# A change to a kernel

A Trainium2 kernel in raw Bass. Each change is traced through the code before it is run; then its result is given, and at the end why.

## The inputs

From the reference program:

~~~python
kernel_name = 'mk_gnn_resnorm_d1_gnn_r32_1c1727'
_drawn_inputs = setup_inputs
def setup_inputs(seed: int=0):
    np.random.seed(seed)
    _w = jnp.asarray
    def _rec_inputs():
        import jax
        import jax.numpy as jnp
        _gk = jax.random.key(seed)
        x = -0.001812 + 1 * jax.random.normal(jax.random.fold_in(_gk, 1), (3125, 32), jnp.float32)
        _s = jax.random.randint(jax.random.fold_in(_gk, 2), (25000,), 0, 3125, jnp.int32)
        _d = jax.random.randint(jax.random.fold_in(_gk, 3), (25000,), 0, 3125, jnp.int32)
        _loop = jnp.arange(3125, dtype=jnp.int32)
        src = jnp.concatenate([_s, _d, _loop])
        dst = jnp.concatenate([_d, _s, _loop])
        _o = jnp.argsort(dst, stable=True)
        src = src[_o]
        dst = dst[_o]
        edge_attr_10 = jax.random.uniform(jax.random.fold_in(_gk, 12), (53125, 10), jnp.float32, 0.0, 0.999998)
        edge_attr_3 = 0.00158508 + 0.999651 * jax.random.normal(jax.random.fold_in(_gk, 13), (53125, 3), jnp.float32)
        edge_weight = jax.random.uniform(jax.random.fold_in(_gk, 14), (53125,), jnp.float32, 0.0, 0.999997)
        return (x, src, dst, edge_attr_10, edge_attr_3, edge_weight)
    x, src, dst, edge_attr_10, edge_attr_3, edge_weight = _rec_inputs()
    def _L0_gnn_setup():
        import jax, jax.numpy as jnp
        import numpy as np
        SQRT3 = 3.0 ** 0.5
        def _mlp(emb, w1, w2):
            h = jax.nn.relu(emb @ w1 / jnp.sqrt(jnp.float32(w1.shape[0])))
            return h @ w2 / jnp.sqrt(jnp.float32(w2.shape[0]))
        key = jax.random.key(seed)
        ks = jax.random.split(key, 10)
        N, E = (10000, 5000)
        x = jax.random.normal(ks[0], (N, 32), jnp.float32)
        edge_src = jax.random.randint(ks[1], (E,), 0, N)
        edge_dst = jax.random.randint(ks[2], (E,), 0, N)
        edge_vec = jax.random.normal(ks[3], (E, 3), jnp.float32)
        emb = jax.random.uniform(ks[4], (E, 10), jnp.float32)
        norm = jax.random.uniform(ks[5], (E,), jnp.float32)
        fc1_w1 = jax.random.normal(ks[6], (10, 16), jnp.float32)
        fc1_w2 = jax.random.normal(ks[7], (16, 512), jnp.float32)
        fc2_w1 = jax.random.normal(ks[8], (10, 16), jnp.float32)
        fc2_w2 = jax.random.normal(ks[9], (16, 384), jnp.float32)
        return dict(x=x, edge_src=edge_src, edge_dst=edge_dst, edge_vec=edge_vec, emb=emb, norm=norm, num_nodes=N, fc1_w1=fc1_w1, fc1_w2=fc1_w2, fc2_w1=fc2_w1, fc2_w2=fc2_w2)
    _L0_gnn_all = _L0_gnn_setup()
    _L0_gnn_in = {k: v for k, v in _L0_gnn_all.items() if k in ('fc1_w1', 'fc1_w2', 'fc2_w1', 'fc2_w2')}
    del _L0_gnn_all
    return {'x': x, 'src': src, 'dst': dst, 'edge_attr_10': edge_attr_10, 'edge_attr_3': edge_attr_3, 'edge_weight': edge_weight, 'L0_gnn_fc1_w1': _L0_gnn_in['fc1_w1'], 'L0_gnn_fc1_w2': _L0_gnn_in['fc1_w2'], 'L0_gnn_fc2_w1': _L0_gnn_in['fc2_w1'], 'L0_gnn_fc2_w2': _L0_gnn_in['fc2_w2']}
def setup_inputs(seed=0):
    import zlib
    import numpy as np
    out = dict(_drawn_inputs(seed))
    spreads = {}
    factors = {}
    for name, (base, spread) in spreads.items():
        noise = np.random.default_rng([zlib.crc32(name.encode()), seed]).standard_normal(out[name].shape)
        drawn = base * np.exp(spread * noise) if base else spread * noise
        out[name] = jnp.asarray(drawn.astype(out[name].dtype))
    for name, factor in factors.items():
        out[name] = (out[name] * factor).astype(out[name].dtype)
    return out
~~~

## The kernel

This version passes the check below. Parts that the changes do not touch are left out, as marked.

~~~python
import math
from contextlib import ExitStack
import concourse.bass as bass
from concourse import mybir
F32 = mybir.dt.float32
BF16 = mybir.dt.bfloat16
I32 = mybir.dt.int32
ALU = mybir.AluOpType
ACT = mybir.ActivationFunctionType
AX = mybir.AxisListType
N = 3125
E = 53125
D = 32
TE = 128
T = 4
BE = TE * T
NB = -(-E // BE)
EP = NB * BE
TILES = NB * T
WIN = 42
PARTS = 3
OH = 10
P = 125
NT = N // P
OC = 40
HID = 10
SB = 12
SUPERS = -(-NB // SB)
CHUNK = 32 * NT
CA = 16
CB = 4
KP = 5
# ... lines 33 to 38 stand in the diff
def program(nc, xp, xt, src_t, dst_t, dst_rows, base_col, bases_row, emb, vec_t, wgt, w1, w2a, w2b, out):
    ctx = ExitStack()
    with ctx:
        def sb(name, shape, dt=F32):
            return ctx.enter_context(nc.sbuf_tensor(name, shape, dt))
        def sem(name):
            return ctx.enter_context(nc.semaphore(name))
        ident = sb("ident", [128, 128])
# ... lines 47 to 51 left out
        rank_i = sb("rank_i", [KP, WIN, PARTS], I32)
        rank = sb("rank", [KP, WIN, PARTS])
        rank_c = sb("rank_c", [KP, WIN, PARTS])
        rank_high = sb("rank_high", [KP, WIN, PARTS], BF16)
        spread_s = sb("spread_s", [KP, WIN, PARTS])
        spread = sb("spread", [KP, WIN, PARTS], BF16)
        strip_sum = sb("strip_sum", [128, D])
        sel_w = sb("sel_w", [128, 8])
        sel_g = sb("sel_g", [128, 4, 8])
        of_group = sb("of_group", [128, 4])
        of_part = sb("of_part", [128, 4])
        sum_m = sb("sum_m", [128, 4, 8])
        rep_m = sb("rep_m", [128, 4, 16, 8], BF16)
        less = [sb(f"less{n}", [128, 128], BF16) for n in range(2)]
        w_first = sb("w_first", [96, 2, 128], BF16)
        w_f = sb("w_f", [128, 128])
        w_z = sb("w_z", [128, 2, D])
        no_rows = sb("no_rows", [WIN, PARTS, D], BF16)
        place_r = [sb(f"place{n}", [KP, CB * BE], BF16) for n in range(3)]
        src_i = sb("src_i", [128, TILES], I32)
# ... lines 72 to 75 left out
        bases = sb("bases", [1, NB], I32)
# ... lines 77 to 80 left out
        e_dram = nc.dram_tensor("e_dram", (PARTS, NB * HID, BE), BF16, kind="Internal").ap()
# ... lines 82 to 87 left out
        emb_r = [sb(f"emb{n}", [96, BE], BF16) for n in range(3)]
        e_in = sb("e_in", [SB * HID, BE])
        e_rest = sb("e_rest", [SB * HID, BE])
        e_part = sb("e_part", [SB * HID, PARTS, BE], BF16)
# ... lines 92 to 109 left out
        def early(rows, size):
            first = at[0]
            at[0] += size
            assert at[0] <= NB * T * OC
            return late[0:rows, first:first + size]
        xt_s = early(P, NT * D).rearrange("p (m c) -> p m c", m=NT)
        x_rest = early(P, NT * D).rearrange("p (m c) -> p m c", m=NT)
        x_part = early(P, PARTS * NT * D // 2).bitcast(BF16).rearrange("p (m n c) -> p m n c", n=PARTS, m=NT)
        vt = early(128, 3 * TILES).rearrange("p (e k) -> p e k", k=3)
        n2_t = early(128, TILES)
        nrm_t = early(128, TILES)
        inv_t = early(128, TILES)
        tmp_t = early(128, TILES)
        dst_row_i = early(NB, BE).bitcast(I32)
        place_f = early(NB, BE)
        place_sq = early(NB, BE)
        bad = early(NB, BE)
        place_part = early(NB, KP * BE // 2).bitcast(BF16).rearrange("p (n e) -> p n e", n=KP)
# ... lines 128 to 133 stand in the diff
        oh_w = z_s[:, 1:3, :].rearrange("p a e -> p (a e)")[:, 0:T * P].rearrange("p (t m) -> p t m", t=T)
        centre = sb("centre", [128, D])
        xt_n = sb("xt_n", [128, CHUNK])
# ... lines 137 to 139 left out
        ps = ctx.enter_context(nc.psum_tensor("ps", [128, 8, 512], F32))
        f_ps = ps[:, 4, :]
        s2_ps = ps[:, 5, :]
        h1_ps = ps[:, 5, :]
        rows_ps = ps[:, 4, 0:T * D].rearrange("p (t d) -> p t d", t=T)
        h2_ps = ps[:, 6, :]
        v_ps = ps[:, 7, :]
        node_ps = ps[:, 6, 0:WIN]
        oht_ps = ps[0:WIN * PARTS, 6, :]
        ohs_ps = ps[:, 4, T * D:T * D + T * WIN].rearrange("p (t m) -> p t m", t=T)
        turned_ps = ps[:, 7, :]
        last_ps = ps[:, 0, :]
        src_loaded = sem("src_loaded")
# ... lines 153 to 157 left out
        place_loaded = [sem(f"place_loaded{n}") for n in range(3)]
        place_stored = sem("place_stored")
        place_step = sem("place_step")
        spread_ready = sem("spread_ready")
        bases_loaded = sem("bases_loaded")
        weights_loaded = sem("weights_loaded")
        wgt_loaded = sem("wgt_loaded")
        nodes_loaded = sem("nodes_loaded")
        pool_consts = sem("pool_consts")
        zeroed = sem("zeroed")
        acc_zeroed = sem("acc_zeroed")
        setup_step = sem("setup_step")
        consts_ready = sem("consts_ready")
        rep_step = sem("rep_step")
# ... lines 172 to 179 left out
        x_rest_ready = sem("x_rest_ready")
        x_stored = sem("x_stored")
        weights_ready = sem("weights_ready")
        place_ready = sem("place_ready")
        r4_ready = sem("r4_ready")
        gathered = [sem(f"gathered{n}") for n in range(4)]
        rows_final = sem("rows_final")
        dst_gathered = sem("dst_gathered")
# ... lines 188 to 193 stand in the diff
        emb_zeroed = sem("emb_zeroed")
        oht_spread = sem("oht_spread")
# ... lines 196 to 204 left out
        h1_done = sem("h1_done")
        h2_done = sem("h2_done")
# ... lines 207 to 215 left out
        u_ready = sem("u_ready")
# ... lines 217 to 241 left out
        def real(m):
            return 0 <= m < NB
        STEPS = range(-5, NB + 1)
        @block.sync
        def _(sp):
# ... lines 247 to 253 stand in the diff
                if q >= 3:
                    sp.wait_ge(ohs_spread, CB * (q - 2))
                    sp.wait_ge(oht_spread, CB * (q - 2))
# ... lines 257 to 263 stand in the diff
                                 ).then_inc(emb_loaded[m % 3], 16)
            def load_super(q):
                rows = min(SB, NB - SB * q) * HID
                if q >= 1:
                    sp.wait_ge(e_part_ready, PARTS * q)
                sp.dma_start(e_in[0:rows], emb[SB * HID * q:SB * HID * q + rows, :]).then_inc(e_loaded, 16)
            def store_super(q):
                rows = min(SB, NB - SB * q) * HID
                sp.wait_ge(e_part_ready, PARTS * (q + 1))
                sp.dma_start(e_dram[:, SB * HID * q:SB * HID * q + rows, :].rearrange("n r e -> r n e"), e_part[0:rows]
                             ).then_inc(e_stored, 16)
# ... lines 275 to 286 stand in the diff
            sp.wait_ge(place_stored, 16)
            load_places(0)
            sp.wait_ge(x_part_ready, PARTS)
            for top, bottom in STRIPES:
# ... lines 291 to 313 stand in the diff
                if real(i + 5) and i + 5 >= 4:
                    load_window(i + 5)
                if i >= 1 and i % SB == 1 and i // SB + 1 < SUPERS:
# ... lines 317 to 323 stand in the diff
            sp.wait_ge(y_ready, 1)
            first, end = HALVES[0]
            for top, bottom in STRIPES:
                sp.dma_start(out.rearrange("(p m) d -> p m d", p=P)[top:bottom, first:end, :], yn[top:bottom, first:end, :]
                             ).then_inc(stored, 16)
            sp.wait_ge(stored, 64)
        @block.gpsimd
        def _(pool):
            def gather(m, first, end):
                n = m % 4
                if first == 0 and m >= 4:
                    pool.wait_ge(fe_copied, m - 3)
                if first == 0 and m == CA:
                    pool.wait_ge(src_loaded, 32)
                for t in range(first, end):
                    nc.gpsimd.indirect_dma_start(
                        xs_r[n][:, t, :], None, xp, bass.IndirectOffsetOnAxis(src_i[:, m * T + t:m * T + t + 1], axis=0)
                    ).then_inc(gathered[n], 16)
# ... lines 342 to 352 left out
            def rest_of_emb(q, n):
                rows = min(SB, NB - SB * q) * HID
                pool.wait_ge(e_part_ready, PARTS * q + n + 1)
                if n == 0:
                    nc.gpsimd.tensor_tensor(e_rest[0:rows], e_in[0:rows], e_part[0:rows, 0, :], ALU.subtract
                                            ).then_inc(e_rest_ready, 1)
                else:
                    nc.gpsimd.tensor_tensor(e_part[0:rows, 2, :], e_rest[0:rows], e_part[0:rows, 1, :], ALU.subtract
                                            ).then_inc(e_part_ready, 1)
            def later_emb(i):
                if i >= 3 and i % SB == 3 and i // SB + 1 < SUPERS:
                    rest_of_emb(i // SB + 1, 0)
                if i >= 4 and i % SB == 4 and i // SB + 1 < SUPERS:
                    rest_of_emb(i // SB + 1, 1)
            def directions(m):
                fe = fe_r[m % 2]
                r = r4[:, T * m:T * m + T, 1:4].unsqueeze(3).to_broadcast([128, T, 3, 16])
# ... lines 370 to 376 left out
                nc.gpsimd.tensor_tensor(along_r[m % 2][:], fe[:, :, 1:4, 0:16], r, ALU.mult)
                nc.gpsimd.tensor_tensor(fe[:, :, 1:4, 16:32], fe[:, :, 0:1, 0:16].to_broadcast([128, T, 3, 16]), r,
                                        ALU.mult).then_inc(directed, 1)
            nc.gpsimd.memset(no_rows[:], 0.0).then_inc(zeroed, 1)
            nc.gpsimd.memset(ones[:], 1.0).then_inc(pool_consts, 1)
            nc.gpsimd.memset(ident[:], 0.0).then_inc(pool_consts, 1)
            nc.gpsimd.iota(iota_i[:], pattern=[[1, P]], base=0, channel_multiplier=0).then_inc(pool_consts, 1)
            nc.gpsimd.iota(rank_i[:], pattern=[[1, WIN], [0, PARTS]], base=0, channel_multiplier=0).then_inc(pool_consts, 1)
            pool.wait_ge(pool_consts, 4)
            nc.gpsimd.affine_select(out=ident[:], in_=ident[:], compare_op=ALU.not_equal, fill=1.0, base=0,
# ... lines 387 to 402 stand in the diff
                        directions(i + 3)
                    if i == -3:
                        gather(2, 0, T)
                    if real(i + 4) and i + 4 >= 3:
                        gather(i + 4, 0, T)
# ... lines 408 to 430 stand in the diff
                        if real(i + 3):
                            directions(i + 3)
                        later_emb(i)
                        if real(i + 5):
                            gather(i + 5, 3, T)
        @block.scalar
        def _(act):
# ... lines 438 to 450 left out
            def copy_u(k):
# ... lines 452 to 454 left out
                nc.scalar.copy(u_r[k % 2][:], s2_ps).then_inc(u_ready, 1)
# ... lines 456 to 477 left out
            def hidden_1(m):
                act.wait_ge(h1_done, m + 1)
                if m >= 2:
                    act.wait_ge(p_done, m - 1)
                nc.scalar.activation(h1_r[m % 2][:], h1_ps, ACT.Relu, scale=1.0 / math.sqrt(10.0)).then_inc(h1_ready, 1)
            def hidden_2(m):
                act.wait_ge(h2_done, m + 1)
                if m >= 3:
                    act.wait_ge(z_done, m - 2)
                nc.scalar.activation(h2_r[m % 3][:], h2_ps, ACT.Relu, scale=1.0 / math.sqrt(10.0)).then_inc(h2_ready, 1)
            def part_of_emb(q, n):
                rows = min(SB, NB - SB * q) * HID
                if n == 0:
                    act.wait_ge(e_loaded, 16 * (q + 1))
                    if q >= 1:
                        act.wait_ge(e_stored, 16 * q)
                else:
                    act.wait_ge(e_rest_ready, q + 1)
                nc.scalar.copy(e_part[0:rows, n, :], (e_in if n == 0 else e_rest)[0:rows]).then_inc(e_part_ready, 1)
            def later_emb(i):
                if i >= 3 and i % SB == 3 and i // SB + 1 < SUPERS:
                    part_of_emb(i // SB + 1, 0)
                if i >= 4 and i % SB == 4 and i // SB + 1 < SUPERS:
                    part_of_emb(i // SB + 1, 1)
            def part_of_x(n):
                if n == 0:
                    act.wait_ge(xt_loaded, 32)
                else:
                    act.wait_ge(x_rest_ready, n)
                nc.scalar.copy(x_part[:, :, n, :], xt_s if n == 0 else x_rest).then_inc(x_part_ready, 1)
            act.dma_start(dst_row_i, dst_rows).then_inc(dst_rows_loaded, 16)
            act.dma_start(base_i[:], base_col).then_inc(dst_rows_loaded, 16)
            act.dma_start(vt[:, 0:TA, :], vec_t[:, 0:TA, :]).then_inc(vect_loaded, 16)
            act.wait_ge(warm_set, 1)
            nc.scalar.activation(warmed[:], warm[:], ACT.Sqrt)
# ... lines 513 to 533 stand in the diff
                if real(i):
                    part_of_v(i, 0)
                if real(i + 1):
# ... lines 537 to 543 stand in the diff
                    copy_sources(i + 3)
                if real(i + 3):
                    copy_rows(i + 3)
# ... lines 547 to 554 left out
                if real(i - 3):
                    tanhs(i - 3)
                if real(i - 1):
# ... lines 558 to 563 stand in the diff
            nc.scalar.activation(warmed[:], warm[:], ACT.Sqrt)
            for n, (first, end) in enumerate(HALVES):
                act.wait_ge(nodes_turned, n + 1)
                nc.scalar.activation(sq[:, first:end, :], yn[:, first:end, :], ACT.Square).then_inc(squared, 1)
            act.wait_ge(var_ready, 1)
            nc.scalar.activation(st[:, 2, :], st[:, 1, :], ACT.Sqrt).then_inc(std_ready, 1)
            first, end = HALVES[1]
            act.wait_ge(y_ready, 2)
            for top, bottom in STRIPES:
                act.dma_start(out.rearrange("(p m) d -> p m d", p=P)[top:bottom, first:end, :], yn[top:bottom, first:end, :]
                              ).then_inc(stored, 16)
        @block.vector
        def _(dve):
            setup = [0]
            def link(ins):
                setup[0] += 1
                ins.then_inc(setup_step, 1)
                dve.wait_ge(setup_step, setup[0])
# ... lines 582 to 587 stand in the diff
                    dve.wait_ge(vect_loaded if first == 0 else vect_rest_loaded, 16)
                    return nc.vector.tensor_tensor(r4[:, part, 1:4], vt[:, part], vt[:, part], ALU.mult)
                if step == 1:
                    return nc.vector.tensor_reduce(n2_t[:, part], r4[:, part, 1:4], AX.X, ALU.add)
                if step == 2:
                    dve.wait_ge(norm_ready, 1 if first == 0 else 2)
                    return nc.vector.reciprocal(inv_t[:, part], nrm_t[:, part])
                if step == 3:
                    return nc.vector.tensor_tensor(tmp_t[:, part], n2_t[:, part], inv_t[:, part], ALU.mult)
                if step == 4:
                    return nc.vector.tensor_tensor(tmp_t[:, part], tmp_t[:, part], inv_t[:, part], ALU.mult)
                if step == 5:
                    return nc.vector.tensor_scalar(tmp_t[:, part], tmp_t[:, part], -0.5, 1.5, ALU.mult, ALU.add)
                if step == 6:
                    return nc.vector.tensor_tensor(inv_t[:, part], inv_t[:, part], tmp_t[:, part], ALU.mult)
                return nc.vector.tensor_tensor(r4[:, part, 1:4], vt[:, part],
                                               inv_t[:, part].unsqueeze(2).to_broadcast([128, end - first, 3]), ALU.mult)
# ... lines 605 to 607 left out
            for n in range(3):
                last = nc.vector.memset(emb_r[n][:], 0.0)
            last.then_inc(emb_zeroed, 1)
            dve.wait_ge(pool_consts, 5)
            link(nc.vector.tensor_copy(rank[:], rank_i[:]))
            link(nc.vector.tensor_tensor(rank_c[:], rank[:], rank[:], ALU.mult))
            link(nc.vector.tensor_scalar(rank_c[:], rank_c[:], -1.0, 1.0, ALU.mult, ALU.add))
            link(nc.vector.tensor_copy(rank_high[:], rank_c[:]))
            dve.wait_ge(dst_rows_loaded, 32)
            link(nc.vector.tensor_copy(base_f[:], base_i[:]))
# ... lines 618 to 632 stand in the diff
            nc.vector.tensor_copy(misfits[:], ps[0:1, 7, 0:1]).then_inc(misfits_ready, 1)
            link(nc.vector.tensor_tensor(rank_c[:], rank_c[:], rank_high[:], ALU.subtract))
            link(nc.vector.tensor_scalar(spread_s[:], rank[:], ident[0:KP, 0:1], 2.0, ALU.mult, ALU.mult))
            for row in (1, 2):
                link(nc.vector.tensor_scalar(spread_s[:], spread_s[:], ident[0:KP, row:row + 1], None, ALU.subtract))
            link(nc.vector.scalar_tensor_tensor(out=spread_s[:], in0=rank_high[:], scalar=ident[0:KP, 3:4], in1=spread_s[:],
                                                op0=ALU.mult, op1=ALU.add))
            link(nc.vector.scalar_tensor_tensor(out=spread_s[:], in0=rank_c[:], scalar=ident[0:KP, 4:5], in1=spread_s[:],
                                                op0=ALU.mult, op1=ALU.add))
            nc.vector.tensor_copy(spread[:], spread_s[:]).then_inc(spread_ready, 1)
            for step in range(2, 7):
# ... lines 644 to 675 stand in the diff
                nc.vector.memset(acc[:], 0.0).then_inc(acc_zeroed, 1)
                link(nc.vector.tensor_reduce(strip_sum[:], ident[:].rearrange("p (g c) -> p c g", g=4), AX.X, ALU.add))
                nc.vector.tensor_scalar(centre[:], strip_sum[:], -1.0 / D, None, ALU.add).then_inc(consts_ready, 1)
            def products(m):
                dve.wait_ge(g_done, m + 1)
                dve.wait_ge(h1_ready, m + 1)
                nc.vector.tensor_tensor(p_s[:], ps[:, 0:4, :], h1_r[m % 2][:].unsqueeze(1).to_broadcast([128, 4, BE]),
                                        ALU.mult).then_inc(p_done, 1)
            def base_of(k):
                if k == 0:
                    dve.wait_ge(bases_loaded, 16)
                return dve.value_load(bases[0:1, k:k + 1], min_val=0, max_val=N - 1)
            def accumulate(k, base):
# ... lines 689 to 691 left out
                nodes = acc[:, bass.ds(base, WIN)]
                nc.vector.tensor_tensor(nodes, nodes, node_ps, ALU.add).then_inc(acc_done, 1)
            def gated(k):
# ... lines 695 to 698 left out
                nc.vector.tensor_tensor(gates, gates, wgt_s[:, T * k:T * k + T].unsqueeze(2).to_broadcast([128, T, 16]),
                                        ALU.mult).then_inc(weighed, 1)
            def outputs(k):
                dve.wait_ge(weighed, k + 1)
                nc.vector.tensor_tensor(eo_all[:, k, :, 16:OC].rearrange("p t (u k) -> p t k u", k=3), m5_r[k % 2][:],
                                        eo_all[:, k, :, 0:8].unsqueeze(2).to_broadcast([128, T, 3, 8]),
                                        ALU.mult).then_inc(eo_done, 1)
# ... lines 706 to 709 left out
            def products2(k):
                dve.wait_ge(rep_done, k + 1)
                dve.wait_ge(h2_ready, k + 1)
                nc.vector.tensor_tensor(z_s[:], ps[:, 0:4, :], h2_r[k % 3][:].unsqueeze(1).to_broadcast([128, 4, BE]),
                                        ALU.mult).then_inc(z_done, 1)
            def gates(k):
# ... lines 716 to 722 left out
                nc.vector.tensor_tensor(m4[:], e_ps[:, :, 0:1, 16:24].to_broadcast([128, T, 3, 8]), r,
                                        ALU.mult).then_inc(vec_step, 1)
                r = r4[:, T * k:T * k + T, :].unsqueeze(3).to_broadcast([128, T, 4, 16])
                nc.vector.tensor_tensor(m1[:], e_ps[:, :, :, 0:16], r, ALU.mult).then_inc(fin_step, 1)
                dve.wait_ge(vec_step, k + 1)
                nc.vector.tensor_tensor(m5_r[k % 2][:], m4[:], e_ps[:, :, 1:4, 16:24], ALU.add).then_inc(e_free, 1)
            def gate_sums(k):
                dve.wait_ge(fin_step, 2 * k + 1)
                nc.vector.tensor_tensor(m2[:], m1[:, :, 0:2, :], m1[:, :, 2:4, :], ALU.add).then_inc(fin_step, 1)
                dve.wait_ge(fin_step, 2 * k + 2)
                nc.vector.tensor_tensor(gsc[:], m2[:, :, 0, :], m2[:, :, 1, :], ALU.add).then_inc(gsc_done, 1)
            for i in STEPS:
# ... lines 735 to 740 left out
                if real(i - 5):
                    base = base_of(i - 5)
                if real(i - 4):
                    gated(i - 4)
                if real(i - 5):
                    accumulate(i - 5, base)
                if real(i - 3):
                    gate_sums(i - 3)
                if real(i - 4):
# ... lines 750 to 758 stand in the diff
                        ins = directions(step, TA, TILES)
                        if step == 1:
                            ins.then_inc(n2_ready, 1)
                        elif step == 7:
# ... lines 763 to 771 left out
            base = base_of(a)
# ... lines 773 to 775 left out
            accumulate(a, base)
            base = base_of(b)
            accumulate(b, base)
            flag = dve.value_load(misfits[0:1, 0:1], min_val=0, max_val=EP)
            gated(d)
            outputs(d)
            for k in (c, d):
                base = base_of(k)
                accumulate(k, base)
            with dve.If(flag):
# ... lines 786 to 789 left out
                with dve.Fori(0, NB) as i:
# ... lines 791 to 795 left out
                    with dve.Fori(0, NT) as m:
                        nc.vector.tensor_tensor(oh_w, iota[:].unsqueeze(1).to_broadcast([128, T, P]),
                                                dst_w[:].unsqueeze(2).to_broadcast([128, T, P]), ALU.is_equal).then_inc(fb_oh, 1)
                        dve.wait_ge(fb_oh, i * NT + m + 1)
                        nc.vector.tensor_scalar(dst_w[:], dst_w[:], -float(P), None, ALU.add).then_inc(fb_step, 1)
                        dve.wait_ge(fb_mm, i * NT + m + 1)
                        nodes = acc[0:D, bass.ds(m * P, P)]
                        nc.vector.tensor_tensor(nodes, nodes, ps[0:D, 0, 0:P], ALU.add).then_inc(fb_step, 1)
# ... lines 804 to 826 left out
            nc.vector.tensor_scalar(st[:, 1, :], st[:, 5, :], 1.0 / D, EPS, ALU.mult, ALU.add).then_inc(var_ready, 1)
# ... lines 828 to 833 left out
            for first, end in HALVES:
                nc.vector.tensor_tensor(yn[:, first:end, :], yn[:, first:end, :],
                                        st[:, 3, first:end].unsqueeze(2).to_broadcast([128, end - first, D]),
                                        ALU.mult).then_inc(y_ready, 1)
        @block.tensor
        def _(pe):
            def spread_places(m):
# ... lines 841 to 849 left out
                first = m % CB * BE
                nc.tensor.matmul(oht_ps, spread[:].rearrange("p m n -> p (m n)"), place_r[(m // CB) % 3][:, first:first + BE],
                                 start=True, stop=True).then_inc(oht_spread, 1)
            def spread_edges(m):
# ... lines 854 to 862 left out
                first = m % CB * BE
                for t in range(T):
                    last = nc.tensor.matmul(ohs_ps[:, t, :], place_r[(m // CB) % 3][:, first + TE * t:first + TE * t + TE],
                                            spread[:, :, 0], start=True, stop=True)
                last.then_inc(ohs_spread, 1)
            def turn_features(m):
# ... lines 869 to 871 left out
                for t in range(T):
                    last = nc.tensor.transpose(f_ps[:, TE * t:TE * t + TE],
                                               fe_r[m % 2][:, t].rearrange("p g c -> p (g c)"), ident[:])
                last.then_inc(f_turned, 1)
            def sum_1(m):
                pe.wait_ge(p_done, m + 1)
                if m == 0:
                    pe.wait_ge(consts_ready, 1)
                    pe.wait_ge(rep_step, 6)
# ... lines 881 to 886 left out
            def less_part(m, n):
                pe.wait_ge(v_step, 3 * m + n + 1)
                nc.tensor.matmul(v_ps, less[n][:], v_s[:], start=False, stop=True, skip_group_check=True).then_inc(s1_step, 1)
            def sum_2(k):
# ... lines 891 to 897 stand in the diff
                for g in range(4):
                    last = nc.tensor.matmul(s2_ps[32 * g:32 * g + 32], w_z[:, min(g, 1), :], z_s[:, g, :],
# ... lines 900 to 910 left out
            def repeat(k):
                pe.wait_ge(p_done, min(k + 2, NB))
                pe.wait_ge(v_step, 3 * k + 3)
                for g in range(4):
                    last = nc.tensor.matmul(ps[:, g, :], rep_m[32 * g:32 * g + 32, g].rearrange("p j c -> p (j c)"), v_s[32 * g:32 * g + 32],
                                            start=True, stop=True)
                last.then_inc(rep_done, 1)
            def rows(m):
# ... lines 919 to 928 left out
            def turn(k):
                pe.wait_ge(u_ready, k + 1)
# ... lines 931 to 934 left out
                    pe.wait_ge(e_free, k)
                for t in range(T):
# ... lines 937 to 950 stand in the diff
                if m >= 2:
                    pe.wait_ge(z_done, m - 1)
# ... lines 953 to 960 left out
            def keep_warm(n):
                for _ in range(n):
# ... lines 963 to 968 stand in the diff
                                         xt_n[32 * g:32 * g + 32, h * CHUNK // 2:(h + 1) * CHUNK // 2], start=True, stop=False)
            for i in STEPS:
# ... lines 971 to 983 left out
                if real(i + 4):
                    spread_edges(i + 4)
# ... lines 986 to 992 stand in the diff
                if real(i):
                    less_part(i, 0)
# ... lines 995 to 1009 left out
            flag = pe.value_load(misfits[0:1, 0:1], min_val=0, max_val=EP)
# ... lines 1011 to 1027 left out
            for h in range(2):
                for g in range(4):
                    first = g * CHUNK + h * CHUNK // 2
# ... lines 1031 to 1033 left out
def kernel(x, src, dst, edge_attr_10, edge_attr_3, edge_weight,
# ... lines 1035 to 1052 left out
    base = dst_p[::BE]
    w1 = np.zeros((3, 32, 2, 128), w11.dtype)
    w1[:, 0:PARTS * HID, 0] = np.tile(np.repeat(w11, 8, axis=1), (PARTS, 1))
    w1[:, 0:PARTS * HID, 1] = np.tile(np.repeat(w21, 8, axis=1), (PARTS, 1))
    kinds = w12.reshape(16, 4, 16, 8).transpose(1, 2, 0, 3).reshape(4, 16, 128)
    w2a = np.zeros((4, 2, 16, 2, 128), w12.dtype)
# ... lines 1059 to 1062 left out
    w2b = np.zeros((128, 2, 4, 8), w22.dtype)
# ... lines 1064 to 1069 left out
             "emb": padded(edge_attr_10, 0.0).reshape(NB, BE, HID).swapaxes(1, 2).reshape(NB * HID, BE), "vec_t": by_tile(vec_p), "wgt": by_tile(wgt_p),
# ... lines 1071 to 1080 left out
~~~

## The check

Each version is built for the chip and then run in the instruction-level simulator with its race detector on. The run must end, and the outputs must be finite and agree with the reference within bounds. A version can fail by a data race, a semaphore race, a deadlock, NaN or inf, wrong values, a read of memory that it has not written, or a refusal by the build. The simulator fills memory that was never written with NaN and refuses most reads of bytes that still belong to an earlier tile.

## Change 1, to the kernel above

~~~diff
--- before.py
+++ after.py
@@ -33,6 +33,7 @@
 TA = CA * T
 HALVES = ((0, 13), (13, NT))
 FIRST = 8
+WHOLE = 3
 STRIPES = ((0, 112), (112, P))
 SQRT3 = math.sqrt(3.0)
 EPS = 1e-5
@@ -128,6 +129,8 @@
         w1_s = early(96, 2 * 128).rearrange("p (n c) -> p n c", n=2)
         w1_mid = early(96, 128).bitcast(BF16).rearrange("p (n c) -> p n c", n=2)
         w2a_s = early(128, 2 * 128).rearrange("p (n c) -> p n c", n=2)
+        e_whole = early(32 + HID, WHOLE * BE).rearrange("p (b e) -> p b e", b=WHOLE)
+        w_whole = early(32 + HID, 128)
         xd = sb("xd", [128, T, D])
         dst_w = sb("dst_w", [128, T])
         eo_s = z_s[:, 0, 0:T * D].rearrange("p (t d) -> p t d", t=T)
@@ -188,6 +191,7 @@
         window_loaded = [sem(f"window_loaded{n}") for n in range(3)]
         emb_loaded = [sem(f"emb_loaded{n}") for n in range(3)]
         e_loaded = sem("e_loaded")
+        whole_loaded = sem("whole_loaded")
         e_part_ready = sem("e_part_ready")
         e_rest_ready = sem("e_rest_ready")
         e_stored = sem("e_stored")
@@ -247,7 +251,9 @@
             def load_window(m):
                 if m >= 3:
                     sp.wait_ge(rows_done, m - 2)
-                base = sp.value_load(bases[0:1, m:m + 1], min_val=0, max_val=N - 1)
+                    base = sp.value_load(bases[0:1, m:m + 1], min_val=0, max_val=N - 1)
+                else:
+                    base = first_bases[m]
                 sp.dma_start(window_r[m % 3][:], x_dram[bass.ds(base, WIN), :, :].rearrange("m n c -> (m n) c")
                              ).then_inc(window_loaded[m % 3], 16)
             def load_places(q):
@@ -257,7 +263,7 @@
                 sp.dma_start(place_r[q % 3][:], place_dram[:, q * CB * BE:(q + 1) * CB * BE]).then_inc(place_loaded[q % 3], 16)
             def load_emb(m):
                 sp.wait_ge(e_stored, 16 * (m // SB + 1))
-                if m >= 3:
+                if m >= WHOLE + 3:
                     sp.wait_ge(h2_done, m - 2)
                 for first in (0, 32, 64):
                     sp.dma_start(emb_r[m % 3][first:first + PARTS * HID], e_dram[:, m * HID:m * HID + HID, :]
@@ -275,12 +281,18 @@
             for top, bottom in STRIPES:
                 sp.dma_start(xt_s[top:bottom], xp.rearrange("(p m) c -> p m c", p=P)[top:bottom]).then_inc(xt_loaded, 16)
             sp.dma_start(src_i[:, 0:TA], src_t[:, 0:TA]).then_inc(src_loaded, 16)
+            sp.dma_start(bases[:], bases_row).then_inc(bases_loaded, 16)
+            sp.dma_start(w2a_s, w2a).then_inc(weights_loaded, 16)
+            for n in range(2):
+                sp.dma_start(e_whole[32 * n:32 * n + HID], emb[0:WHOLE * HID].rearrange("(b h) e -> h b e", h=HID)
+                             ).then_inc(whole_loaded, 16)
+                sp.dma_start(w_whole[32 * n:32 * n + HID], w1[0:HID, n, :]).then_inc(whole_loaded, 16)
             load_super(0)
             sp.dma_start(w1_s, w1).then_inc(weights_loaded, 16)
-            sp.dma_start(w2a_s, w2a).then_inc(weights_loaded, 16)
-            sp.dma_start(bases[:], bases_row).then_inc(bases_loaded, 16)
             sp.wait_ge(zeroed, 1)
             sp.dma_start(x_dram[N:N + WIN, :, :], no_rows[:]).then_inc(x_stored, 16)
+            sp.wait_ge(bases_loaded, 16)
+            first_bases = [sp.value_load(bases[0:1, m:m + 1], min_val=0, max_val=N - 1) for m in range(3)]
             sp.wait_ge(place_step, 4)
             of_blocks = place_dram.rearrange("n (b e) -> b n e", b=NB)
             sp.dma_start(of_blocks[0:FIRST], place_part[0:FIRST]).then_inc(place_stored, 16)
@@ -291,23 +303,21 @@
                 sp.dma_start(x_dram[0:N, :, :].rearrange("(p m) n c -> p m n c", p=P)[top:bottom], x_part[top:bottom]
                              ).then_inc(x_stored, 16)
             sp.dma_start(of_blocks[FIRST:NB], place_part[FIRST:NB]).then_inc(place_stored, 16)
-            sp.wait_ge(bases_loaded, 16)
             sp.wait_ge(x_stored, 48)
             load_window(0)
             load_window(1)
-            sp.wait_ge(emb_zeroed, 1)
             load_window(2)
-            load_emb(1)
             sp.dma_start(vt[:, TA:TILES, :], vec_t[:, TA:TILES, :]).then_inc(vect_rest_loaded, 16)
             load_window(3)
-            sp.dma_start(src_i[:, TA:TILES], src_t[:, TA:TILES]).then_inc(src_loaded, 16)
-            load_emb(2)
             sp.wait_ge(place_stored, 32)
             load_places(1)
+            sp.dma_start(src_i[:, TA:TILES], src_t[:, TA:TILES]).then_inc(src_loaded, 16)
             sp.dma_start(w_z[:].rearrange("p n c -> p (n c)"), w2b).then_inc(weights_loaded, 16)
             sp.dma_start(wgt_s[:], wgt).then_inc(wgt_loaded, 16)
             sp.dma_start(dst_i[:], dst_t).then_inc(dst_loaded, 16)
             load_places(2)
+            store_super(0)
+            sp.wait_ge(emb_zeroed, 1)
             for i in STEPS:
                 if i == 3:
                     sp.dma_start(xt_n[:], xt).then_inc(nodes_loaded, 16)
@@ -317,7 +327,7 @@
                     load_super(i // SB + 1)
                 if i >= 6 and i % SB == 6 and i // SB + 1 < SUPERS:
                     store_super(i // SB + 1)
-                if real(i + 3) and i + 3 >= 3:
+                if real(i + 3) and i + 3 >= WHOLE:
                     load_emb(i + 3)
                 if i >= 0 and i % CB == 0 and CB * (i // CB + 3) < NB:
                     load_places(i // CB + 3)
@@ -387,16 +397,13 @@
                                     pattern=[[-1, 128]], channel_multiplier=1).then_inc(pool_consts, 1)
             nc.gpsimd.memset(place_part[:, 3:KP, :], 1.0).then_inc(place_step, 1)
             pool.wait_ge(src_loaded, 16)
-            gather(0, 0, 3)
-            rest_of_emb(0, 0)
-            gather(0, 3, T)
+            gather(0, 0, T)
+            gather(1, 0, T)
             pool.wait_ge(misfits_ready, 1)
             flag = pool.value_load(misfits[0:1, 0:1], min_val=0, max_val=EP)
             with pool.If(flag):
-                rest_of_emb(0, 1)
                 pool.wait_ge(dst_loaded, 16)
                 pool.wait_ge(r4_ready, 1)
-                gather(1, 0, T)
                 for i in STEPS:
                     if real(i + 3):
                         rows_at_destinations(i + 3)
@@ -408,23 +415,15 @@
                     later_emb(i)
             with pool.Else():
                 pool.sem_inc(rows_final, NB)
-                rest_of_emb(0, 1)
-                gather(1, 0, 2)
                 pool.wait_ge(r4_ready, 1)
                 for i in STEPS:
                     if i < 1:
                         if real(i + 3):
                             directions(i + 3)
-                        if i == -3:
-                            gather(1, 2, T)
-                        if i == -3:
-                            gather(2, 0, T)
-                        if i == -2:
-                            gather(3, 0, 2)
-                        if i == -1:
-                            gather(3, 2, T)
-                        if i >= -1:
-                            gather(i + 5, 0, T)
+                        if i >= -2:
+                            gather(i + 4, 0, T)
+                        if i == 0:
+                            gather(5, 0, T)
                     else:
                         if real(i + 5):
                             gather(i + 5, 0, 3)
@@ -513,21 +512,14 @@
             part_of_x(0)
             act.wait_ge(place_ready, 1)
             nc.scalar.copy(place_part[:, 0, :], place_f).then_inc(place_step, 1)
+            part_of_x(1)
             act.wait_ge(place_ready, 2)
             nc.scalar.copy(place_part[:, 1, :], place_sq).then_inc(place_step, 1)
-            part_of_x(1)
+            part_of_x(2)
             part_of_emb(0, 0)
-            part_of_x(2)
-            part_of_emb(0, 1)
             act.wait_ge(n2_ready, 1)
             nc.scalar.activation(nrm_t[:, 0:TA], n2_t[:, 0:TA], ACT.Sqrt).then_inc(norm_ready, 1)
-            act.wait_ge(e_part_ready, PARTS)
-            act.dma_start(e_dram[:, 0:SB * HID, :].rearrange("n r e -> r n e"), e_part[0:SB * HID]).then_inc(e_stored, 16)
             copy_oht(0)
-            act.wait_ge(emb_zeroed, 1)
-            act.wait_ge(e_stored, 16)
-            for first in (0, 32, 64):
-                act.dma_start(emb_r[0][first:first + PARTS * HID], e_dram[:, 0:HID, :]).then_inc(emb_loaded[0], 16)
             for i in STEPS:
                 if real(i):
                     hidden_2(i)
@@ -537,7 +529,7 @@
                     hidden_1(i + 1)
                 if real(i):
                     part_of_v(i, 1)
-                if i == -1:
+                if i == 2:
                     act.wait_ge(n2_ready, 2)
                     nc.scalar.activation(nrm_t[:, TA:TILES], n2_t[:, TA:TILES], ACT.Sqrt).then_inc(norm_ready, 1)
                 if real(i + 3) and i < 2:
@@ -558,6 +550,8 @@
                     copy_u(i - 1)
                 if real(i + 2):
                     copy_f(i + 2)
+                if i == -2:
+                    part_of_emb(0, 1)
                 later_emb(i)
             tanhs(NB - 2)
             tanhs(NB - 1)
@@ -582,6 +576,15 @@
             def rest_of_x(n):
                 dve.wait_ge(x_part_ready, n + 1)
                 nc.vector.tensor_tensor(x_rest, xt_s if n == 0 else x_rest, x_part[:, :, n, :], ALU.subtract).then_inc(x_rest_ready, 1)
+            def rest_of_emb(n):
+                rows = SB * HID
+                dve.wait_ge(e_part_ready, n + 1)
+                if n == 0:
+                    nc.vector.tensor_tensor(e_rest[0:rows], e_in[0:rows], e_part[0:rows, 0, :], ALU.subtract
+                                            ).then_inc(e_rest_ready, 1)
+                else:
+                    nc.vector.tensor_tensor(e_part[0:rows, 2, :], e_rest[0:rows], e_part[0:rows, 1, :], ALU.subtract
+                                            ).then_inc(e_part_ready, 1)
             def directions(step, first, end):
                 part = slice(first, end)
                 if step == 0:
@@ -618,15 +621,15 @@
             link(nc.vector.tensor_copy(place_f, dst_row_i))
             link(nc.vector.tensor_scalar(place_f, place_f, base_f[:], None, ALU.subtract))
             nc.vector.engine_nop().then_inc(place_ready, 1)
+            rest_of_x(0)
             nc.vector.tensor_tensor(place_sq, place_f, place_f, ALU.mult).then_inc(place_ready, 1)
-            rest_of_x(0)
-            link(nc.vector.tensor_scalar(bad, place_f, float(WIN), None, ALU.is_ge))
+            dve.wait_ge(x_rest_ready, 1)
+            rest_of_x(1)
             dve.wait_ge(place_step, 3)
             nc.vector.tensor_tensor(place_part[:, 2, :], place_sq, place_part[:, 1, :], ALU.subtract).then_inc(place_step, 1)
+            link(nc.vector.tensor_scalar(bad, place_f, float(WIN), None, ALU.is_ge))
             link(nc.vector.scalar_tensor_tensor(out=bad, in0=place_f, scalar=0.0, in1=bad, op0=ALU.is_lt, op1=ALU.add))
             nc.vector.tensor_reduce(ext[0:NB], bad, AX.X, ALU.add).then_inc(misfit_parts, 1)
-            dve.wait_ge(x_rest_ready, 1)
-            rest_of_x(1)
             link(directions(0, 0, TA))
             directions(1, 0, TA).then_inc(n2_ready, 1)
             dve.wait_ge(misfit_sum, 1)
@@ -644,32 +647,37 @@
                 link(directions(step, 0, TA))
             directions(7, 0, TA).then_inc(r4_ready, 1)
             c1, c2 = 0.25 / math.sqrt(32.0), 1.0 / 16.0
-            dve.wait_ge(weights_loaded, 32)
-            link(nc.vector.tensor_copy(w_first[:], w1_s))
-            link(nc.vector.tensor_tensor(w1_s, w1_s, w_first[:], ALU.subtract))
-            link(nc.vector.tensor_copy(w1_mid, w1_s))
-            nc.vector.tensor_copy(w_first[32:64], w1_mid[32:64]).then_inc(weights_ready, 1)
-            nc.vector.tensor_tensor(w_first[64:96], w1_s[64:96], w1_mid[64:96], ALU.subtract).then_inc(weights_ready, 1)
+            dve.wait_ge(weights_loaded, 16)
             link(nc.vector.tensor_scalar(w_f[:], w2a_s[:, 1, :], c1 * SQRT3, None, ALU.mult))
             nc.vector.scalar_tensor_tensor(out=w_f[:], in0=w2a_s[:, 0, :], scalar=c1, in1=w_f[:], op0=ALU.mult,
                                            op1=ALU.add).then_inc(weights_ready, 1)
             link(nc.vector.tensor_reduce(sel_w[:], ident[:].rearrange("p (j c) -> p c j", j=16), AX.X, ALU.add))
             link(nc.vector.memset(sum_m[:, 3:4, :], 0.0))
             nc.vector.tensor_copy(sum_m[:, 0:3, :], sel_w[:].unsqueeze(1).to_broadcast([128, 3, 8])).then_inc(consts_ready, 1)
-            link(nc.vector.tensor_reduce(of_group[:], ident[:].rearrange("p (g c) -> p g c", g=4), AX.X, ALU.add))
-            link(nc.vector.tensor_reduce(of_part[:], ident[:].rearrange("p (g n c) -> p n g c", g=4, n=4), AX.XY, ALU.add))
-            nc.vector.tensor_scalar(less[1][:], ident[:], of_part[:, 2:3], -1.0, ALU.mult, ALU.mult).then_inc(rep_step, 1)
-            link(nc.vector.tensor_tensor(of_part[:, 0:1], of_part[:, 0:1], of_part[:, 1:2], ALU.add))
-            link(nc.vector.tensor_tensor(of_part[:, 1:2], of_part[:, 1:2], of_part[:, 2:3], ALU.add))
-            link(nc.vector.tensor_tensor(of_part[:, 0:1], of_part[:, 0:1], of_part[:, 2:3], ALU.add))
-            nc.vector.tensor_scalar(less[0][:], ident[:], of_part[:, 1:2], -1.0, ALU.mult, ALU.mult).then_inc(rep_step, 1)
-            for g in range(4):
-                link(nc.vector.tensor_scalar(sel_g[:, g, :], sel_w[:], of_group[:, g:g + 1], of_part[:, 0:1], ALU.mult, ALU.mult))
-                nc.vector.tensor_copy(rep_m[:, g], sel_g[:, g, :].unsqueeze(1).to_broadcast([128, 16, 8])).then_inc(rep_step, 1)
-            def late_constants():
+            rest_of_emb(0)
+            def repeat_constants():
+                link(nc.vector.tensor_reduce(of_group[:], ident[:].rearrange("p (g c) -> p g c", g=4), AX.X, ALU.add))
+                link(nc.vector.tensor_reduce(of_part[:], ident[:].rearrange("p (g n c) -> p n g c", g=4, n=4), AX.XY, ALU.add))
+                nc.vector.tensor_scalar(less[1][:], ident[:], of_part[:, 2:3], -1.0, ALU.mult, ALU.mult).then_inc(rep_step, 1)
+                link(nc.vector.tensor_tensor(of_part[:, 0:1], of_part[:, 0:1], of_part[:, 1:2], ALU.add))
+                link(nc.vector.tensor_tensor(of_part[:, 1:2], of_part[:, 1:2], of_part[:, 2:3], ALU.add))
+                link(nc.vector.tensor_tensor(of_part[:, 0:1], of_part[:, 0:1], of_part[:, 2:3], ALU.add))
+                nc.vector.tensor_scalar(less[0][:], ident[:], of_part[:, 1:2], -1.0, ALU.mult, ALU.mult).then_inc(rep_step, 1)
+                for g in range(4):
+                    link(nc.vector.tensor_scalar(sel_g[:, g, :], sel_w[:], of_group[:, g:g + 1], of_part[:, 0:1], ALU.mult, ALU.mult))
+                    nc.vector.tensor_copy(rep_m[:, g], sel_g[:, g, :].unsqueeze(1).to_broadcast([128, 16, 8])).then_inc(rep_step, 1)
+            def first_weights():
+                dve.wait_ge(weights_loaded, 32)
+                link(nc.vector.tensor_copy(w_first[:], w1_s))
+                link(nc.vector.tensor_tensor(w1_s, w1_s, w_first[:], ALU.subtract))
+                link(nc.vector.tensor_copy(w1_mid, w1_s))
+                nc.vector.tensor_copy(w_first[32:64], w1_mid[32:64]).then_inc(weights_ready, 1)
+                nc.vector.tensor_tensor(w_first[64:96], w1_s[64:96], w1_mid[64:96], ALU.subtract).then_inc(weights_ready, 1)
+            def second_weights():
                 dve.wait_ge(weights_loaded, 48)
                 link(nc.vector.tensor_scalar(w_z[:], w_z[:], c2, None, ALU.mult))
                 nc.vector.tensor_scalar(w_z[:, 0, 16:24], w_z[:, 0, 16:24], SQRT3, None, ALU.mult).then_inc(weights_ready, 1)
+            def late_constants():
                 nc.vector.tensor_copy(iota[:], iota_i[:]).then_inc(consts_ready, 1)
                 dve.wait_ge(dst_loaded, 16)
                 nc.vector.tensor_copy(dst_f[:], dst_i[:]).then_inc(place_ready, 1)
@@ -750,9 +758,15 @@
                     outputs(i - 4)
                 if real(i + 2):
                     sum_along(i + 2)
+                if i == -2:
+                    repeat_constants()
+                    rest_of_emb(1)
                 if i == 0:
+                    first_weights()
+                    second_weights()
+                if i == 2:
                     late_constants()
-                for step, at_step in enumerate((-2, -2, 0, 0, 0, 1, 1, 1)):
+                for step, at_step in enumerate((0, 1, 3, 3, 3, 4, 4, 4)):
                     if i == at_step:
                         if step >= 1 and step != 2:
                             dve.wait_ge(r4_step, step if step < 2 else step - 1)
@@ -891,7 +905,6 @@
                 pe.wait_ge(z_done, k + 1)
                 if k == 0:
                     pe.wait_ge(weights_ready, 4)
-                    pe.wait_ge(consts_ready, 3)
                 pe.wait_ge(h1_ready, min(k + 3, NB))
                 if k + 2 >= NB:
                     pe.wait_ge(u_ready, k)
@@ -937,14 +950,23 @@
                     last = nc.tensor.transpose(ps[:, bank, TE * t:TE * t + TE], u_r[k % 2][:, TE * t:TE * t + TE], ident[:])
                 last.then_inc(tr_done, 1)
             def hidden_1(m):
-                pe.wait_ge(emb_loaded[m % 3], 48 * (m // 3 + 1))
-                if m >= 3:
-                    pe.wait_ge(u_ready, m - 2)
+                if m < WHOLE:
+                    pe.wait_ge(whole_loaded, 64)
+                    nc.tensor.matmul(h1_ps, w_whole[0:HID], e_whole[0:HID, m, :], start=True, stop=True).then_inc(h1_done, 1)
+                    return
+                if m == WHOLE:
+                    pe.wait_ge(weights_ready, 3)
+                pe.wait_ge(emb_loaded[m % 3], 48 * (m // 3))
+                pe.wait_ge(u_ready, m - 2)
                 nc.tensor.matmul(h1_ps, w_first[:, 0, :], emb_r[m % 3][:], start=True, stop=True).then_inc(h1_done, 1)
             def hidden_2(m):
                 pe.wait_ge(oht_copied, min(m + 4, NB))
                 if m + 3 >= NB:
                     pe.wait_ge(acc_done, m - 5)
+                if m < WHOLE:
+                    nc.tensor.matmul(h2_ps, w_whole[32:32 + HID], e_whole[32:32 + HID, m, :], start=True, stop=True
+                                     ).then_inc(h2_done, 1)
+                    return
                 nc.tensor.matmul(h2_ps, w_first[:, 1, :], emb_r[m % 3][:], start=True, stop=True).then_inc(h2_done, 1)
             def first_layer(m):
                 pe.wait_ge(f_copied, m + 1)
@@ -963,6 +985,7 @@
                     nc.tensor.matmul(ps[:, 1, 0:128], ident[:], ident[:], start=True, stop=True)
             def nodes_themselves():
                 pe.wait_ge(nodes_loaded, 16)
+                pe.wait_ge(consts_ready, 3)
                 for h in range(2):
                     for g in range(4):
                         nc.tensor.matmul(ps[32 * g:32 * g + 32, 2 + h, 0:CHUNK // 2], centre[32 * g:32 * g + 32],
@@ -986,7 +1009,7 @@
                 if real(i + 3):
                     rows(i + 3)
                 if i == -1:
-                    pe.wait_ge(weights_ready, 3)
+                    pe.wait_ge(weights_ready, 1)
                     pe.wait_ge(misfits_ready, 1)
                 if real(i + 1):
                     hidden_1(i + 1)
~~~

### Trace

1. The hunks in order.
 - `WHOLE = 3`, plus early buffers `e_whole` [42, 3, 512] and `w_whole` [42, 128], and the semaphore `whole_loaded`.
 - `load_window` takes bases 0..2 from `first_bases`. `load_emb` now guards its slot from m >= 6.
 - SP start: `bases` and `w2a` move ahead, four whole loads are new, `w1` comes after `load_super(0)`, the bases are read early, `load_emb(1)` and `load_emb(2)` go, and `store_super(0)` comes before the steps.
 - Pool: `rest_of_emb(0, ...)` goes and the gathers are reordered.
 - Act: `part_of_x` moves earlier, the `e_dram` store and `emb_r[0]` load go, the second Sqrt moves to i=2 and `part_of_emb(0, 1)` to i=-2.
 - DVE: gets `rest_of_emb(n)`; `rest_of_x` and `bad` are reordered; `weights_loaded` is waited for in three stages (16, 32, 48); `repeat_constants` and the `w_first` weights enter the loop, and late constants move to i=2; directions move to i=0..4.
 - PE: `hidden_1` and `hidden_2` use the whole buffers for m<3, and several waits change threshold.

2. Space in the early area. NB is 104, so the limit is 104·4·40 = 16640 words. The x buffers take 2800, vt 1248, four tile arrays 1664, the four NB-row arrays 2048, place_part 1280, and w1_s, w1_mid and w2a_s together 640, giving 9680. The new pair adds 1536 + 128, giving 11344. The assertion holds with room to spare. What else overlays `late` stands in omitted lines; if it is `eo_all`, `e_whole` starts at offset 9680 or later, in block 60 or later, far after the last `e_whole` read at m=2.

3. Operands of the new matmuls. `w_whole[0:10]` by `e_whole[0:10, m, :]` is K=10, M=128, N=512, all F32 in SBUF, into bank 5. The second uses start partition 32 for both operands, a legal row-tile position. The writers are the four loads, each adding 16, and `pe.wait_ge(whole_loaded, 64)` needs all of them. `w1` repeats the same ten rows per part, so rows 0..9 are the unsplit weights. Correct values.

4. Do the `emb_loaded` counts still fit? Each `load_emb` makes three DMAs, 48 in all. The first use of slot 0 is now m=3, and PE waits 48·(3//3) = 48; m=4 and m=5 likewise; m=6 waits 96. The last, m=103, waits 48·34 on slot 1, whose loads are m=4, 7, ..., 103, which is 34 loads. The overwrite at m=6 waits `h2_done` 4, after block 3 was read. The zeroing is awaited before the loop. The counts agree.

5. Can `store_super(0)` before the SP loop deadlock? It waits `e_part_ready` 3. The first comes from Act before its loop, the second from Act at i=-2 after `copy_f(0)`, the third from DVE at i=-2. Windows 0..3 and places 0..2 were issued before it, and `load_window(4)` is first issued at SP step -1. Act's second needs `e_rest_ready` 1, which DVE issues before its loop. DVE's `rest_of_emb(1)` waits for 2. No edge leads back to SP among the printed lines.

6. Reuse for super 1: `load_super(1)` waits `e_part_ready` 3, and Act's write of `e_part` for q=1 waits `e_stored` 16. Pool then waits 4, which follows all three increments of super 0. So moving the subtraction to DVE keeps `e_in`, `e_rest` and `e_part` ordered.

7. The x and place reordering. DVE: `rest_of_x(0)`, place_sq, wait `x_rest_ready` 1, `rest_of_x(1)` after `x_part_ready` 2. Act: `part_of_x(0)`, place part 0, `part_of_x(1)`, place part 1, `part_of_x(2)`. DVE's `place_step` 3 needs Act's place part 1, which precedes `part_of_x(2)`. No cycle; `x_rest` is overwritten only after Act has read it.

8. `weights_loaded`. SP now issues, with no wait between them, `sp.dma_start(w2a_s, w2a).then_inc(weights_loaded, 16)`, four whole loads, `load_super(0)` (at q=0 it has no wait), and `sp.dma_start(w1_s, w1).then_inc(weights_loaded, 16)`. DVE executes `dve.wait_ge(weights_loaded, 16)` and then reads `w2a_s`. Which increments can bring the value to 16? The Trainium skill's DMA page states that a DMA's increment is posted per engine, that completion is not FIFO per issuing engine, and that two DMAs in flight on one semaphore can fill each other's count. So 16 can be met by w1's share while part of w2a has not landed. Issue order on SP does not exclude this.

9. Does something else hold w1 back until DVE has passed that wait? SP's preceding lines are loads; its first wait afterwards is `sp.wait_ge(zeroed, 1)`, after w1 is issued. Nothing on DVE's side waits separately for w2a. The removed code waited for 32, which needed both of these first two transfers. The new 16 names a subset of two open transfers.

10. The second stage: `dve.wait_ge(weights_loaded, 32)` in `first_weights` at DVE i=0 guards `w1_s`. The third transfer, w_z, is issued before SP reaches `store_super(0)`. It sits behind only `load_window(3)` (`rows_done` 1) and `place_stored` 32, and no printed line ties it to DVE having passed 32 at i=0. So unless w_z is issued after the w2a and w1 transfers are known complete, w2a plus w_z can meet 32 with w1 incomplete. By contrast, vt's halves keep separate semaphores, and `place_stored` is awaited at 16 before its second store.

11. Remaining thresholds. `weights_ready` now counts w_f first, then two for w_first, then w_z; PE waits 1 at i=-1, 3 at m=3 and 4 in `sum_2(0)`: consistent. `rep_step` 6 is produced at DVE i=-2, before `sum_1(0)`. `consts_ready` 3 moved to `nodes_themselves`, which reads `centre`. For directions, step 1 at i=1 feeds Act's Sqrt at i=2, awaited by DVE at i=3; blocks from 16 on use it.

12. Gathers in the Else branch: 0 and 1 before the branch, 2 at i=-2, 3 at -1, 4 and 5 at 0, then 6 from i=1. Each block is gathered once, and `directions(0..3)` precede or follow in workable order. The three SP bases are read after `bases_loaded` 16.

13. Weighing: counts, space, aliasing and blocking order close. The staged wait at 16 on `weights_loaded` does not close, because increments of several open transfers can satisfy it. DVE's wait for 16 is met first, and the unordered read of `w2a_s` follows from it. The forecast is a semaphore race; the doubt is whether the race detector treats transfers of one SP queue as finishing in order.

Verdict before the run: it fails with a semaphore race (chance of passing: 20 in 100).

### Result

The version failed with a semaphore race.

~~~text
SemaphoreRace: DVE (I-11479) waits for semaphore $113 weights_loaded >= 16, which can be met by SP (I-56) (incremented it to 16) and also by SP (I-62) (incremented it to 32): on hardware the wait may pass after either.
~~~

## Trying a fix

Steps 8 and 9 found it. The named `weights_loaded` >= 16 is DVE's wait before reading `w2a_s`; I-56 matches the w2a transfer and I-62 the w1 transfer. Each of the three transfers needs its own semaphore.

~~~diff
--- before.py
+++ after.py
@@ -193,4 +193,6 @@
         e_loaded = sem("e_loaded")
         whole_loaded = sem("whole_loaded")
+        w2a_loaded = sem("w2a_loaded")
+        w2b_loaded = sem("w2b_loaded")
         e_part_ready = sem("e_part_ready")
         e_rest_ready = sem("e_rest_ready")
@@ -283,5 +285,5 @@
             sp.dma_start(src_i[:, 0:TA], src_t[:, 0:TA]).then_inc(src_loaded, 16)
             sp.dma_start(bases[:], bases_row).then_inc(bases_loaded, 16)
-            sp.dma_start(w2a_s, w2a).then_inc(weights_loaded, 16)
+            sp.dma_start(w2a_s, w2a).then_inc(w2a_loaded, 16)
             for n in range(2):
                 sp.dma_start(e_whole[32 * n:32 * n + HID], emb[0:WHOLE * HID].rearrange("(b h) e -> h b e", h=HID)
@@ -313,5 +315,5 @@
             load_places(1)
             sp.dma_start(src_i[:, TA:TILES], src_t[:, TA:TILES]).then_inc(src_loaded, 16)
-            sp.dma_start(w_z[:].rearrange("p n c -> p (n c)"), w2b).then_inc(weights_loaded, 16)
+            sp.dma_start(w_z[:].rearrange("p n c -> p (n c)"), w2b).then_inc(w2b_loaded, 16)
             sp.dma_start(wgt_s[:], wgt).then_inc(wgt_loaded, 16)
             sp.dma_start(dst_i[:], dst_t).then_inc(dst_loaded, 16)
@@ -648,5 +650,5 @@
             directions(7, 0, TA).then_inc(r4_ready, 1)
             c1, c2 = 0.25 / math.sqrt(32.0), 1.0 / 16.0
-            dve.wait_ge(weights_loaded, 16)
+            dve.wait_ge(w2a_loaded, 16)
             link(nc.vector.tensor_scalar(w_f[:], w2a_s[:, 1, :], c1 * SQRT3, None, ALU.mult))
             nc.vector.scalar_tensor_tensor(out=w_f[:], in0=w2a_s[:, 0, :], scalar=c1, in1=w_f[:], op0=ALU.mult,
@@ -668,5 +670,5 @@
                     nc.vector.tensor_copy(rep_m[:, g], sel_g[:, g, :].unsqueeze(1).to_broadcast([128, 16, 8])).then_inc(rep_step, 1)
             def first_weights():
-                dve.wait_ge(weights_loaded, 32)
+                dve.wait_ge(weights_loaded, 16)
                 link(nc.vector.tensor_copy(w_first[:], w1_s))
                 link(nc.vector.tensor_tensor(w1_s, w1_s, w_first[:], ALU.subtract))
@@ -675,5 +677,5 @@
                 nc.vector.tensor_tensor(w_first[64:96], w1_s[64:96], w1_mid[64:96], ALU.subtract).then_inc(weights_ready, 1)
             def second_weights():
-                dve.wait_ge(weights_loaded, 48)
+                dve.wait_ge(w2b_loaded, 16)
                 link(nc.vector.tensor_scalar(w_z[:], w_z[:], c2, None, ALU.mult))
                 nc.vector.tensor_scalar(w_z[:, 0, 16:24], w_z[:, 0, 16:24], SQRT3, None, ALU.mult).then_inc(weights_ready, 1)
~~~

After the patch `w2a_loaded`, `weights_loaded` and `w2b_loaded` each receive one increment of 16 and have one printed wait for 16, so no other transfer can satisfy a wait. Issue order and the overlap of transfers stay as the change made them. Two more semaphores are needed, and a left-out line might still wait on `weights_loaded` for more than 16, though none is likely. A fault hidden behind the first message, such as a race in the overlaid early buffers, is the larger doubt. Chance of passing: 77 in 100.

The patched version passed the check.

The pass confirms that the patched waits no longer trip the check; the patched version was not run on a chip. The patch cures the fault: each transfer has a counter of its own and DVE waits for its full 16. It adds no order and gives up no overlap, only two semaphores. Three semaphores were one way and not the only one, as the text before the patch has it: a shared semaphore is also safe where each later transfer is ordered after the earlier wait, or after the increments that this wait counts. The split for w_z against w1 was not tested alone.

## Why change 1 failed

The deciding rule is on the DMA page of the Trainium skill: a DMA's engines post their increments separately, completion is not FIFO per issuing engine, and transfers in flight on one semaphore fill each other's count.

Before the change DVE's first wait was for 32, the total of w1 and w2a, which SP issued first.

By the same page a chip could read stale `w2a_s` too (not run).

The trace in hindsight. The forecast was right. Step 8 decided it, and step 9 closed the escape that something might order w1 behind DVE's wait.

One phrase in step 10 is false: w_z "sits behind only" `rows_done` 1 and `place_stored` 32. SP also waits before it for `zeroed` 1, `bases_loaded` 16, `place_step` 4, `place_stored` 16, `x_part_ready` 3 and `x_stored` 48. None of these is a wait for DVE to pass 32.

Step 2's overlay rests on an omitted line. Step 13's doubt is settled: the race detector does not assume that the transfers of one SP queue finish in order.

To carry over. When a change splits one wait for the total of several DMAs into staged thresholds on the same semaphore, check that the increments of each later DMA are ordered after the wait for the earlier threshold, or after the completion of the DMAs which that wait counts; otherwise they can meet that wait.
